# A change to a kernel

A Trainium2 kernel in raw Bass. Each change is traced through the code before it is run; then its result is given, and at the end why.

## The inputs

From the reference program:

~~~python
kernel_name = 'mk_seq_preln_d1_jaxref_r4_237fb2'
~~~

The reference program's inputs, by name, type and shape:

~~~text
L0_attn_x: float32 [4, 1024, 256]
L0_attn_wq: float32 [256, 1024]
L0_attn_wk_down: float32 [256, 64]
L0_attn_wv_down: float32 [256, 64]
L0_attn_wk_up: float32 [32, 128]
L0_attn_wv_up: float32 [32, 128]
L0_attn_wo: float32 [1024, 256]
L0_ffn_attn_mask: bool [1024, 1024]
L0_ffn_Wg: float32 [256, 16]
L0_ffn_Wq: float32 [16, 256, 64]
L0_ffn_bq: float32 [16, 64]
L0_ffn_Wkv: float32 [16, 256, 128]
L0_ffn_bkv: float32 [16, 128]
L0_ffn_Wo: float32 [16, 64, 256]
L0_ffn_bo: float32 [256]
L0_ffn_ln_g: float32 [256]
L0_ffn_ln_b: float32 [256]
~~~

## The kernel

This version passes the check below. Parts that the changes do not touch are left out, as marked.

~~~python
from contextlib import ExitStack
import concourse.bass as bass
from concourse import mybir
B, T, D = 4, 1024, 256
NH, NKV, DH, DL = 8, 2, 128, 32
HG = NH // NKV
P = 128
TT = T // P
CH = 512
NC = T // CH
CT = CH // P
ND = D // P
KS = 3 * DL
KM = KS + 2
# ... lines 15 to 17 left out
TILES = [(c, kt) for c in range(NC) for kt in range(CT * (c + 1))]
NE = len(TILES)
# ... lines 20 to 40 left out
MX = mx_units()
NMX = len(MX)
MX_C0 = sum(u[0] < CT for u in MX)
# ... lines 44 to 57 left out
FIRST, MID, LAST = 0, 1, 2
# ... lines 59 to 69 left out
USES_AT = {
    FIRST: [WINDOW0_FIRST, WINDOW1],
    MID: [WINDOW0, WINDOW1],
    LAST: [without(WINDOW0, "xT0", "xT1", "xT2", "xT3", "k0", "k1", "qa0", "qa1"),
           without(WINDOW1, "qb0", "qb1", "v", "m0")],
}
USES_END = ["sum1", "sT1", "rT1", "f2", "f3"]
NORM1_AT = [(e, part) for e in range(4) for part in (0, 2)]
POOL_AT = {1: [("clear", 1), ("clear", 2), ("add", 1, 0, 2)],
           3: [("clear", 3), ("add", 1, 2, HG), ("add", 3, 0, HG)],
           5: [("add", 5, 0, HG)],
# ... lines 81 to 88 stand in the diff
    with ExitStack() as ctx:
        def sb(name, shape, dtype=F):
            return ctx.enter_context(nc.sbuf_tensor(name, shape, dtype))
        def ps(name, shape, dtype=F):
            return ctx.enter_context(nc.psum_tensor(name, shape, dtype))
        def sem(name):
            return ctx.enter_context(nc.semaphore(name))
        ident = sb("ident", [P, P])
# ... lines 97 to 100 left out
        lng = sb("lng", [P, D])
        lnb = sb("lnb", [P, D])
# ... lines 103 to 108 left out
        xn = sb("xn", [P, TT, D])
# ... lines 110 to 115 left out
        qs = [sb(f"qs{g}", [KM, NC, HG, CH], R) for g in range(NKV)]
        ks = [sb(f"ks{g}", [KM, T], R) for g in range(NKV)]
        v = [sb(f"v{g}", [P, TT, DL]) for g in range(NKV)]
        pr = sb("pr", [P, 8, HG, CH])
        u_raw = sb("u_raw", [P, CH])
        s_raw = sb("s_raw", [P, CH])
        r_q = sb("r_q", [P, CT, HG])
        r_wide = sb("r_wide", [P, CT, HG, DL])
# ... lines 124 to 139 stand in the diff
        wo_in = pr[:, 1, :, :].rearrange("p a b -> p (a b)").rearrange("p (h n) -> p h n", h=NH)
        wqT = pr[:, 2, :, :].rearrange("p a b -> p (a b)").rearrange("p (h n) -> p h n", h=NH)
        mx_ps = [ps(f"mx_ps{i}", [P, 2 * CH]) for i in range(2)]
        st_ps = [ps(f"st_ps{i}", [P, CH]) for i in range(2)]
        u_ps = ps("u_ps", [P, CH])
        sh_ps = ps("sh_ps", [P, CH])
        start_ps = [sh_ps, st_ps[0], st_ps[1], u_ps]
# ... lines 147 to 150 left out
        x0_in = [sem(f"x0_in{i}") for i in range(2 * NC)]
        x_in = [sem(f"x_in{b}") for b in range(1, B)]
        const_step = sem("const_step")
        consts_ready = sem("consts_ready")
        sh_full = sem("sh_full")
        sh_read = sem("sh_read")
        start_read = [sem(f"start_read{i}") for i in range(4)]
# ... lines 158 to 164 stand in the diff
        exp_done = sem("exp_done")
        diag_done = sem("diag_done")
        pair_done = sem("pair_done")
# ... lines 168 to 172 left out
        qstack_in = [[sem(f"qstack_in{g}{c}") for c in range(NC)] for g in range(NKV)]
        kstack_in = [[sem(f"kstack_in{g}{c}") for c in range(NC)] for g in range(NKV)]
        stats_step = sem("stats_step")
# ... lines 176 to 189 stand in the diff
        def wait_apart(eng, *waits):
# ... lines 191 to 197 stand in the diff
            return w * (NE // 2) + (PAIRS_AHEAD + pairs)
# ... lines 199 to 205 stand in the diff
            if isinstance(b, int) and b == 0:
                return 0
            return (b - 1) * uses_of(MID) + uses_of(FIRST)
        def start_bank(name):
            return start_ps[USES_START.index(name) % len(start_ps)]
        def start_sem(name):
            return start_read[USES_START.index(name) % len(start_ps)]
        def start_full(name):
            return USES_START.index(name) + 1
        def wait_start(eng, name):
            eng.wait_ge(start_sem(name), USES_START.index(name) // len(start_ps) + 1)
        def sh_fills(n):
            return n + (len(USES_START) + 1)
        def use_no(b, g, kind, name):
# ... lines 220 to 230 stand in the diff
            for i in range(2 * NC):
                sp.dma_start(x[:, 0, 2 * i:2 * i + 2, :],
                             x_d[0].rearrange("(i t p) d -> i p t d", t=2, p=P)[i]).then_inc(x0_in[i], 16)
            sp.dma_start(wo_in, wo_d.rearrange("(h p) n -> p h n", p=P)).then_inc(wo_loaded, 16)
            def load_x(b):
                sp.dma_start(x[:, b, :, :], x_d[b].rearrange("(t p) d -> p t d", p=P)).then_inc(x_in[b - 1], 16)
            def stack_hi(nb, *pieces):
                for kind, g, c in pieces:
                    s = slice(c * CH, (c + 1) * CH)
                    if kind == "k":
                        sp.wait_ge(hi_ready, nb * 6 + (1, 3)[c])
                        for piece in (0, 2):
                            sp.dma_start(ks[g][piece * DL:(piece + 1) * DL, s].bitcast(F),
                                         k_hi[g * DL:(g + 1) * DL, s].bitcast(F)).then_inc(kstack_in[g][c], 16)
                    else:
                        sp.wait_ge(hi_ready, nb * 6 + ((2, 4), (5, 6))[g][c])
# ... lines 247 to 259 left out
            wait_start(sp, "k0")
            stack_lo(("k", 0, 0))
            wait_start(sp, "qa0")
            stack_lo(("q", 0, 0))
            stack_hi(0, ("k", 0, 1), ("q", 0, 1))
            wait_start(sp, "k1")
            stack_lo(("k", 0, 1))
            wait_start(sp, "qa1")
# ... lines 268 to 270 left out
            wait_start(sp, "qb0")
            stack_lo(("k", 1, 0), ("q", 1, 0))
            stack_hi(0, ("k", 1, 1), ("q", 1, 1))
            wait_start(sp, "qb1")
            stack_lo(("k", 1, 1), ("q", 1, 1))
            sp.dma_start(lng[:, :], lng_d[None, :].to_broadcast([P, D])).then_inc(ln_in, 16)
            sp.dma_start(lnb[:, :], lnb_d[None, :].to_broadcast([P, D])).then_inc(ln_in, 16)
            for b in range(2, B):
# ... lines 279 to 287 stand in the diff
                stack_lo(("k", 0, 0))
                sp.wait_ge(sh_read, use_no(b, 0, kind, "qa0") + 1)
                stack_lo(("q", 0, 0))
                sp.wait_ge(st_full, w * NST + NST)
                stack_hi(b + 1, ("k", 0, 1), ("q", 0, 1))
                sp.wait_ge(sh_read, use_no(b, 0, kind, "k1") + 1)
# ... lines 294 to 299 stand in the diff
                stack_lo(("q", 1, 0), ("k", 1, 0))
                sp.wait_ge(st_full, w * NST + 2 * NST)
# ... lines 302 to 316 stand in the diff
        @block.tensor
        def _(pe):
            def shared(n):
                if isinstance(n, int) and n == 0:
                    wait_start(pe, USES_START[(len(USES_START) - 1) // 4 * 4])
                else:
                    pe.wait_ge(sh_read, n)
# ... lines 324 to 327 left out
            def st(w, g, n):
# ... lines 329 to 332 left out
                if n == 0 or ST[n - 1][0] != e:
                    if kt == 0:
                        pe.wait_ge(rows_in, w * 64 + 32 * (c + 1))
# ... lines 336 to 339 left out
            def mx(w, bb, g, n):
# ... lines 341 to 351 left out
                bank = mx_ps[n % 2]
                together = max(1, CH // pitch) if own else 1
                for i0 in range(0, nh, together):
                    heads = range(i0, i0 + together)
                    for i in heads:
                        last = nc.tensor.matmul(bank[:, i * pitch:i * pitch + width],
                                                qs[g][0:KS, t // CT, h0 + i, t % CT * P:(t % CT + 1) * P],
                                                ks[g][0:KS, k0:k0 + width], start=i == i0, stop=not own)
                    if own:
                        diagonals = bank[:, i0 * pitch:(i0 + together) * pitch].rearrange(
                            "p (h k) -> p h k", h=together)[:, :, width - P:width]
                        last = nc.tensor.matmul(diagonals, ident_r[:, :], mask_r[:, 0:together, :], start=False, stop=True)
                last.then_inc(mx_full, 1)
            def pv(w, g, e):
# ... lines 366 to 376 left out
                for h in range(HG):
                    last = nc.tensor.matmul(u_ps[h * DL:(h + 1) * DL, off:CH], v[g][:, kt, :],
                                            pr[:, slot, h, off:CH], start=kt == 0, stop=kt == CT * (c + 1) - 1)
                last.then_inc(pv_done, 1)
            def sums(w, c):
                pairs = [e for e in range(0, NE, 2) if TILES[e][0] == c]
                for e in pairs:
                    off = first_query(*TILES[e])
                    pe.wait_ge(pair_done, pair_count(w, e // 2 + 1))
                    for h in range(HG):
                        last = nc.tensor.matmul(sh_ps[h * DL:(h + 1) * DL, off:CH], ones[:, :],
                                                pr[:, e // 2, h, off:CH], start=e == pairs[0], stop=e == pairs[-1])
                return last
            def fill(name, n, w, wn, nb):
                bank = sh_ps
                if n is None:
                    starting(name)
                    bank = start_bank(name)
# ... lines 395 to 398 left out
                if kind == "xT":
                    pe.wait_ge(xn_ready, nb * TT + (2 * c + 2))
                    for i in range(2):
                        for d in range(ND):
                            j = 2 * i + d
                            last = nc.tensor.transpose(bank[:, j * P:(j + 1) * P],
                                                       xn[:, 2 * c + i, d * P:(d + 1) * P], ident[:, :])
                elif kind == "k":
# ... lines 407 to 410 left out
                    for d in range(ND):
                        last = nc.tensor.matmul(bank[0:NKV * DL, :], wkd[:, d, :],
                                                xnT[:, d, c * CH:(c + 1) * CH], start=d == 0, stop=d == ND - 1)
                elif kind in ("qa", "qb"):
                    if n is None:
                        wait_start(pe, "wq0" if kind == "qa" else "wq1")
                    for d in range(ND):
                        gq = 0 if kind == "qa" else 1
                        last = nc.tensor.matmul(bank[:, :], wqk[:, d, gq * P:(gq + 1) * P],
                                                xnT[:, d, c * CH:(c + 1) * CH], start=d == 0, stop=d == ND - 1)
                elif kind == "v":
                    for t in range(TT):
                        for d in range(ND):
                            last = nc.tensor.matmul(bank[:, t * NKV * DL:(t + 1) * NKV * DL],
# ... lines 425 to 434 stand in the diff
                    for t in range(CT):
                        last = nc.tensor.transpose(bank[:, t * P:(t + 1) * P], s_raw[:, t * P:(t + 1) * P],
                                                   ident[:, :])
                elif kind == "rT":
                    pe.wait_ge(wide_ready, w * NC + (1 - c))
                    for t in range(CT):
                        last = nc.tensor.transpose(bank[:, t * P:(t + 1) * P],
                                                   r_wide[:, t, :, :].rearrange("p h l -> p (h l)"), ident[:, :])
                else:
# ... lines 444 to 447 left out
                    for i in range(2):
                        t = 2 * c + i
                        for gg in range(NKV):
                            last = nc.tensor.matmul(bank[:, i * D:(i + 1) * D], uT[gg][:, t * P:(t + 1) * P],
                                                    wvo[:, gg, :], start=gg == 0, stop=gg == NKV - 1)
                last.then_inc(sh_full, 1)
            pe.sem_inc(pv_done, PV_AHEAD)
            def fold(name):
# ... lines 456 to 459 left out
                for d in range(ND):
                    for h in range(HG):
                        last = nc.tensor.matmul(start_bank(name)[:, (d * HG + h) * DL:(d * HG + h + 1) * DL],
# ... lines 463 to 465 left out
            for name in USES_START:
# ... lines 467 to 474 left out
                elif name == "wo":
                    starting("wo")
                    pe.wait_ge(wo_loaded, 16)
                    for h in range(NH):
                        gg, j = h // HG, h % HG
                        last = nc.tensor.matmul(start_bank("wo")[j * DL:(j + 1) * DL, gg * D:(gg + 1) * D],
# ... lines 481 to 489 left out
            def batch(b, kind):
                for g in range(NKV):
                    w = b * 2 + g
                    wn = b * 2 + (g + 1)
                    no_m = kind == LAST and g == 1
                    for e in range(NE):
                        units = list(range(ST_END[e - 1], ST_END[e])) if e else []
                        after = []
                        if e == NE - 1 and not no_m:
                            after = list(range(ST_END[0]))
                        beside = mx_beside(kind, g, e)
                        names = USES_AT[kind][g][e]
                        for part in range(4):
                            if units:
                                st(w, g, units.pop(0))
                            elif after and part >= 2:
                                st(wn, 1 - g, after.pop(0))
                            if part == 1 and names[0]:
                                fill(names[0], use_no(b, g, kind, names[0]), w, wn, b + 1)
                            if part == 1 and e:
                                pv(w, g, e - 1)
                            for _ in range(mx_share(beside, part)):
                                ahead, n = beside.pop(0)
                                if ahead:
                                    mx(wn, b + g, 1 - g, n)
                                else:
                                    mx(w, b, g, n)
                            if part == 3 and names[1]:
                                fill(names[1], use_no(b, g, kind, names[1]), w, wn, b + 1)
                    if after:
                        st(wn, 1 - g, after.pop(0))
                    pv(w, g, NE - 1)
                    for n in after:
                        st(wn, 1 - g, n)
# ... lines 524 to 530 left out
        def _(act):
# ... lines 532 to 560 left out
            def read(name, n, w, g, nb):
                bank = sh_ps if n is not None else start_bank(name)
                done = sh_read if n is not None else start_sem(name)
# ... lines 564 to 572 left out
                if kind == "xT":
                    dst = xnT[:, :, 2 * c * P:2 * (c + 1) * P].rearrange("p d (i q) -> p i d q", i=2)
                    nc.scalar.activation(dst, bank[:, :].rearrange("p (i d q) -> p i d q", i=2, d=ND), ACT.Copy
                                         ).then_inc(done, 1)
# ... lines 577 to 582 left out
                elif kind in ("qa", "qb"):
# ... lines 584 to 587 left out
                    nc.scalar.activation(q_hi[:, c * CH:(c + 1) * CH], bank[:, :], ACT.Copy
                                         ).then_inc(hi_ready, 1)
                elif kind == "sum":
                    nc.scalar.activation(s_raw[:, :], bank[:, :], ACT.Copy).then_inc(done, 1)
                elif kind == "v":
                    if not (isinstance(nb, int) and nb == 0):
                        act.wait_ge(v_ready, nb * 2)
# ... lines 595 to 613 stand in the diff
            act.dma_start(wqT, wq_d).then_inc(wq_in, 16)
            def setup(name, dst, src):
                act.wait_ge(sh_full, start_full(name))
                nc.scalar.activation(dst, src, ACT.Copy).then_inc(start_sem(name), 1)
            for name in USES_START:
                if name[:2] == "wq":
                    g = int(name[-1])
                    setup(name, wqk[:, :, g * P:(g + 1) * P].rearrange("p d (l h) -> p d h l", h=HG),
# ... lines 622 to 630 left out
            def batch(b, kind):
                for g in range(NKV):
                    w = b * 2 + g
                    no_before = kind == FIRST and g == 0
                    sums = [None if no_before else sum0_before(b, g, kind),
                            None if no_before else use_no(b, g, kind, "sum1")]
                    for e in range(NE):
                        names = USES_AT[kind][g][e]
                        def read_use(name):
                            if name:
                                read(name, use_no(b, g, kind, name), w, g, b + 1)
                        if e:
                            many = ST_END[e] - ST_END[e - 1] > 2
                            exps(w, e, sums[TILES[e][0]], (lambda: read_use(names[0])) if many else None)
                            if not many:
                                read_use(names[0])
# ... lines 647 to 652 stand in the diff
                        exps(b * 2 + 2, 0, use_no(b, 1, kind, "sum0"))
                    copy_u(w, 1)
                    if g and kind != LAST:
                        act.wait_ge(sh_read, use_no(b, 1, kind, "v") + 1)
                        take_v()
            batch(0, FIRST)
            for b in range(1, B - 1):
                batch(b, MID)
# ... lines 661 to 690 stand in the diff
                last.then_inc(stats_step, 1)
                dve.wait_ge(stats_step, count)
                for t in tiles:
                    last = nc.vector.bn_aggr(mv1[:, b, t, :], st1[:, b, t, :])
                last.then_inc(stats_ready, 1)
# ... lines 696 to 698 left out
            def norm1_apply(bb, t):
                if bb and t == 0:
                    dve.wait_ge(rstd1_ready, NC + bb)
                nc.vector.tensor_scalar(xn[:, t, :], x[:, bb, t, :], mv1[:, bb, t, 0:1],
                                        rstd1[:, bb, t:t + 1], ALU.subtract, ALU.mult).then_inc(xn_ready, 1)
            def reciprocals(n):
                dve.wait_ge(sh_full, sh_fills(n))
                nc.vector.reciprocal(r_q[:, :, :], sh_ps[:, :].rearrange("p (t h l) -> p t h l", t=CT, h=HG)[:, :, :, 0]
                                     ).then_inc(sh_read, 1)
            def divide(w, g, c, n):
                dve.wait_ge(sh_full, sh_fills(n))
                dve.wait_ge(u_read, u_count(w, c + 1))
                nc.vector.tensor_tensor(uT[g][:, c * CH:(c + 1) * CH], sh_ps[:, :], u_raw[:, :], ALU.mult
                                        ).then_inc(sh_read, 1)
                dve.wait_ge(sh_read, n + 1)
                dve.sem_inc(u_ready, 1)
            def residual(b, j, n):
                dve.wait_ge(sh_full, sh_fills(n))
                two = x[:, b, 2 * j:2 * j + 2, :]
                nc.vector.tensor_tensor(two, sh_ps[:, :].rearrange("p (i d) -> p i d", i=2), two, ALU.add
                                        ).then_inc(sh_read, 1)
                wait_apart(dve, (sh_read, n + 1))
                for t in range(2 * j, 2 * j + 2):
                    last = nc.vector.bn_stats(st2[:, t % CT, :], x[:, b, t, :])
                if j % 2:
                    last.then_inc(ln_step, 1)
            def norm2_stats(steps):
                wait_apart(dve, (ln_step, steps + 1))
# ... lines 727 to 750 stand in the diff
                order = ["k0", "qa0", "k1", "qa1", "qb0", "qb1"]
                bank = sh_ps if n is not None else start_bank(name)
                done = sh_read if n is not None else start_sem(name)
                dve.wait_ge(sh_full, start_full(name) if n is None else sh_fills(n))
                dve.wait_ge(hi_ready, nb * len(order) + (order.index(name) + 1))
                s = slice(c * CH, (c + 1) * CH)
                if kind == "k":
                    nc.vector.tensor_tensor(k_lo[:, s], bank[0:NKV * DL, :], k_hi[:, s].bitcast(F), ALU.subtract
                                            ).then_inc(done, 1)
                else:
                    nc.vector.tensor_tensor(q_lo[:, s], bank[:, :], q_hi[:, s].bitcast(F), ALU.subtract
                                            ).then_inc(done, 1)
            dve.sem_inc(u_ready, U_AHEAD)
            dve.sem_inc(u_read, U_AHEAD)
# ... lines 765 to 768 left out
            for c in range(NC):
# ... lines 770 to 772 left out
                dve.wait_ge(rstd1_ready, c + 1)
                for t in range(c * CT, (c + 1) * CT):
                    norm1_apply(0, t)
            for name in USES_START:
# ... lines 777 to 795 stand in the diff
                    divide(w, g, 0, n)
                if name == "rT1":
                    divide(w - 1, 1 - g, 1, n)
# ... lines 799 to 805 stand in the diff
                    no_m = kind == LAST and g == 1
                    for e in range(NE):
                        units = mx_beside(kind, g, e)
                        here = list(units)
                        names = USES_AT[kind][g][e]
                        for part in range(4):
                            if part == 1 and names[0]:
                                use(names[0], b, g, kind)
                            for _ in range(mx_share(units, part)):
                                ahead, n = units.pop(0)
# ... lines 816 to 861 stand in the diff
            nc.gpsimd.affine_select(out=ident[:, :], in_=ident[:, :], compare_op=ALU.not_equal, fill=1.0, base=0,
                                    pattern=[[-1, P]], channel_multiplier=1).then_inc(const_step, 1)
            nc.gpsimd.affine_select(out=mask[:, :], in_=mask[:, :], compare_op=ALU.is_ge, fill=MASKED, base=0,
                                    pattern=[[-1, P]], channel_multiplier=1).then_inc(const_step, 1)
# ... lines 866 to 882 stand in the diff
                slot = e // 2 if e % 2 == 0 else 6 + (e // 2) % 2
                wait_apart(pool, (exp_done, w * NST + ST_END[e]))
                blk = pr[:, slot, :, off:off + P]
                nc.gpsimd.affine_select(out=blk, in_=blk, compare_op=ALU.is_ge, fill=0.0, base=0,
                                        pattern=[[0, HG], [1, P]], channel_multiplier=-1).then_inc(diag_done, 1)
            def pair(w, e, h0, h1):
# ... lines 889 to 891 left out
                if kt >= CT * c:
                    pool.wait_ge(diag_done, w * TT + (kt + 1))
# ... lines 894 to 896 left out
                last = nc.gpsimd.tensor_tensor(even, even, pr[:, 6 + (e // 2) % 2, h0:h1, off:CH], ALU.add)
                if h1 == HG:
# ... lines 899 to 911 stand in the diff
                powers = 0 if kind == FIRST else b * 2 - 1
                pows = NC + 1 + sum((i > 0) + (i + 2 < B) + 1 for i in range(b))
                for g in range(NKV):
                    w = b * 2 + g
                    for e in range(1, NE):
                        for what, tile, *heads in POOL_AT.get(e, []):
                            if what == "add":
                                pair(w, tile, *heads)
                            elif tile < NE:
# ... lines 921 to 939 stand in the diff
                batch(b, MID)
            powers, pows = batch(B - 1, LAST)
            rsqrt2(powers + 1, pows + 1)
            add_bias(B - 1, 1, USES_ALL + len(USES_END))
# ... lines 944 to 962 left out
~~~

## The check

Each version is built for the chip and then run in the instruction-level simulator with its race detector on. The run must end, and the outputs must be finite and agree with the reference within bounds. A version can fail by a data race, a semaphore race, a deadlock, NaN or inf, wrong values, a read of memory that it has not written, or a refusal by the build. The simulator fills memory that was never written with NaN and refuses most reads of bytes that still belong to an earlier tile.

## Change 1, to the kernel above

~~~diff
--- before.py
+++ after.py
@@ -81,8 +81,11 @@
            7: [("clear", 8), ("add", 7, 0, 2)],
            9: [("clear", 9), ("add", 7, 2, HG)],
            11: [("clear", 10), ("add", 9, 0, 2), ("clear", 11), ("add", 9, 2, HG), ("clear", NE), ("add", 11, 0, HG)]}
-APPLY0, APPLY0_END = 10, 1
-APPLY1 = 7
+HALF0_AT, HALF1_AT = 1, 8
+SCALE0_AT, SCALE1_AT = 2, 9
+ADD0_AT, ADD1_AT = 3, 10
+RSQRT1_AT, BIAS1_AT = 6, 7
+RSQRT0_AT, BIAS0_AT = 9, 11
 def program(nc, x_d, wq_d, wkd_d, wvd_d, up_d, wo_d, lng_d, lnb_d, out_d):
     F, R = mybir.dt.float32, mybir.dt.float32r
     ACT, ALU, AX = mybir.ActivationFunctionType, mybir.AluOpType, mybir.AxisListType
@@ -124,16 +127,20 @@
         uT = [sb(f"uT{g}", [P, T]) for g in range(NKV)]
         mx_part = sb("mx_part", [P, NC, 2, HG, CT])
         mx_all = sb("mx_all", [P, HG, CT])
-        mx_split = sb("mx_split", [P, 2, HG, CT], R)
-        mx_row = sb("mx_row", [2 * HG * CT, P], R)
+        mx_hi = sb("mx_hi", [HG * CT, P], R)
+        mx_lo = sb("mx_lo", [HG * CT, P], R)
         st1 = sb("st1", [P, B, TT, 6])
         mv1 = sb("mv1", [P, B, TT, 2])
         var1 = sb("var1", [P, TT])
+        neg = sb("neg", [P, TT])
+        neg2 = sb("neg2", [P, CT])
         rstd1 = sb("rstd1", [P, B, TT])
+        shift1 = sb("shift1", [P, B, TT])
         st2 = sb("st2", [P, CT, 6])
         mv2 = sb("mv2", [P, CT, 2])
         var2 = sb("var2", [P, CT])
         rstd2 = sb("rstd2", [P, CT])
+        shift2 = sb("shift2", [P, CT])
         x1b = sb("x1b", [P, CT, D])
         y = sb("y", [P, CT, D])
         mask = y[:, 0, 0:P]
@@ -158,7 +165,7 @@
         hi_ready = sem("hi_ready")
         mx_full = sem("mx_full")
         mx_free = sem("mx_free")
-        mx_step = sem("mx_step")
+        mx_hi_ready = sem("mx_hi_ready")
         max_ready = sem("max_ready")
         rows_in = sem("rows_in")
         st_full = sem("st_full")
@@ -176,14 +183,18 @@
         stats_ready = sem("stats_ready")
         pool_step = sem("pool_step")
         rstd1_ready = sem("rstd1_ready")
+        shift1_ready = sem("shift1_ready")
+        shift2_ready = sem("shift2_ready")
+        half_ready = sem("half_ready")
+        y_step = sem("y_step")
         ln_step = sem("ln_step")
         var_ready = sem("var_ready")
         rstd_ready = sem("rstd_ready")
         xn_ready = sem("xn_ready")
         x1_ready = sem("x1_ready")
-        x1b_ready = sem("x1b_ready")
         y_ready = sem("y_ready")
         out_done = sem("out_done")
+        x1b_ready = sem("x1b_ready")
         carrier = sem("carrier")
         def flat(table):
             return [name for e in range(NE) for name in table[e] if name]
@@ -191,7 +202,7 @@
             for s, v in waits:
                 eng.wait_ge(s, v)
                 eng.sem_inc(carrier, 1)
-        PV_AHEAD, PAIRS_AHEAD, U_AHEAD, Y_AHEAD = 3, 2, 1, 1
+        PV_AHEAD, PAIRS_AHEAD, U_AHEAD = 3, 2, 1
         def pv_count(w, tiles):
             return w * NE + (PV_AHEAD + tiles)
         def pair_count(w, pairs):
@@ -199,7 +210,7 @@
         def u_count(w, chunks):
             return w * NC + (U_AHEAD + chunks)
         def y_count(b, chunks):
-            return b * NC + (Y_AHEAD + chunks)
+            return b * NC + chunks
         def uses_of(kind):
             return sum(len(flat(USES_AT[kind][g])) for g in range(NKV))
         def uses_before(b):
@@ -220,11 +231,17 @@
             before = len(flat(USES_AT[kind][0])) if g else 0
             return uses_before(b) + (before + flat(USES_AT[kind][g]).index(name))
         USES_ALL = uses_before(B - 1) + uses_of(LAST)
+        def m0_use(w):
+            b, g = divmod(w - 1, NKV)
+            return use_no(b, g, FIRST if b == 0 else LAST if b == B - 1 else MID, "m0")
         def sum0_before(b, g, kind):
             if g:
                 return use_no(b, 0, kind, "sum0")
             names = flat(USES_AT[MID][1])
             return uses_before(b) - (len(names) - names.index("sum0"))
+        def row_of(w, c, part):
+            return (qs[w % NKV][KS + part:KS + part + 1, c, :, :].rearrange("p h q -> p (h q)")
+                    .rearrange("p (r q) -> p r q", q=P).bitcast(F))
         block = ctx.enter_context(nc.Block())
         @block.sync
         def _(sp):
@@ -279,9 +296,14 @@
                 load_x(b)
             def batch(b, kind):
                 w = b * 2
+                put_rows(w, 1, use_no(b, 0, kind, "m1"))
                 if kind != FIRST:
                     put(b - 1, 0)
+                put_rows(w + 1, 0, use_no(b, 0, kind, "m0"))
+                if kind == LAST:
                     put(b - 1, 1)
+                    put_rows(w + 1, 1, use_no(b, 1, kind, "m1"))
+                    return
                 sp.wait_ge(st_full, w * NST + ST_END[7])
                 stack_hi(b + 1, ("k", 0, 0), ("q", 0, 0))
                 sp.wait_ge(sh_read, use_no(b, 0, kind, "k0") + 1)
@@ -294,6 +316,10 @@
                 stack_lo(("k", 0, 1))
                 sp.wait_ge(sh_read, use_no(b, 0, kind, "qa1") + 1)
                 stack_lo(("q", 0, 1))
+                if kind != FIRST:
+                    put(b - 1, 1)
+                put_rows(w + 1, 1, use_no(b, 1, kind, "m1"))
+                put_rows(w + 2, 0, use_no(b, 1, kind, "m0"))
                 sp.wait_ge(st_full, w * NST + (NST + ST_END[7]))
                 stack_hi(b + 1, ("q", 1, 0), ("k", 1, 0))
                 sp.wait_ge(sh_read, use_no(b, 1, kind, "qb0") + 1)
@@ -302,15 +328,23 @@
                 stack_hi(b + 1, ("q", 1, 1), ("k", 1, 1))
                 sp.wait_ge(sh_read, use_no(b, 1, kind, "qb1") + 1)
                 stack_lo(("q", 1, 1), ("k", 1, 1))
+            def put_rows(w, c, n):
+                sp.wait_ge(mx_hi_ready, w * NC + c + 1)
+                sp.dma_start(row_of(w, c, 0), mx_hi[:, :].bitcast(F)).then_inc(rows_in, 16)
+                if n is None:
+                    wait_start(sp, "m0")
+                else:
+                    sp.wait_ge(sh_read, n + 1)
+                sp.dma_start(row_of(w, c, 1), mx_lo[:, :].bitcast(F)).then_inc(rows_in, 16)
             def put(b, c):
-                wait_apart(sp, (y_ready, y_count(b, c + 1)))
+                sp.wait_ge(y_ready, y_count(b, c + 1))
                 sp.dma_start(out_d.rearrange("b (c t p) d -> b c p t d", c=NC, p=P)[b, c], y[:, :, :]
                              ).then_inc(out_done, 16)
+            put_rows(0, 0, None)
             batch(0, FIRST)
             for b in range(1, B - 1):
                 batch(b, MID)
-            put(B - 2, 0)
-            put(B - 2, 1)
+            batch(B - 1, LAST)
             put(B - 1, 0)
             put(B - 1, 1)
             sp.wait_ge(out_done, 16 * y_count(B, 0))
@@ -425,10 +459,13 @@
                                                     xnT[:, d, t * P:(t + 1) * P], wvd[:, d, :],
                                                     start=d == 0, stop=d == ND - 1)
                 elif kind == "m":
-                    pe.wait_ge(max_ready, wn * NC + 1 if c == 0 else w * NC + 2)
-                    last = nc.tensor.transpose(bank[0:2 * HG * CT, 0:P],
-                                               mx_split[:, :, :, :].rearrange("p a h t -> p (a h t)").bitcast(F),
-                                               ident[:, :])
+                    if c == 0:
+                        pe.wait_ge(mx_free, wn * NMX + MX_C0)
+                        m = mx_part[:, 0, 1, :, :]
+                    else:
+                        pe.wait_ge(max_ready, w + 1)
+                        m = mx_all[:, :, :]
+                    last = nc.tensor.transpose(bank[0:HG * CT, 0:P], m.rearrange("p h t -> p (h t)"), ident[:, :])
                 elif kind == "sum":
                     last = sums(w - c, c)
                 elif kind == "sT":
@@ -595,19 +632,23 @@
                     nc.scalar.activation(v_both[:, :, :].rearrange("p t n -> p (t n)"), bank[:, :], ACT.Copy
                                          ).then_inc(done, 1)
                 else:
-                    wm, gm = (w + 1, 1 - g) if c == 0 else (w, g)
-                    if not (isinstance(wm, int) and wm == 0 and c == 0):
+                    wm = w + 1 if c == 0 else w
+                    if not (wm == 0 and c == 0):
                         act.wait_ge(rows_in, wm * 64 + 32 * c)
-                    nc.scalar.activation(mx_row[:, :], bank[0:2 * HG * CT, 0:P], ACT.Copy).then_inc(done, 1)
-                    if n is None:
-                        wait_start(act, name)
-                    else:
-                        act.wait_ge(sh_read, n + 1)
-                    for part in range(2):
-                        act.dma_start(qs[gm][KS + part:KS + part + 1, c, :, :].rearrange("p h q -> p (h q)")
-                                      .rearrange("p (r q) -> p r q", q=P).bitcast(F),
-                                      mx_row[part * HG * CT:(part + 1) * HG * CT, :].bitcast(F)
-                                      ).then_inc(rows_in, 16)
+                    nc.scalar.activation(mx_hi[:, :], bank[0:HG * CT, 0:P], ACT.Copy, scale=-1.0).then_inc(mx_hi_ready, 1)
+            def normal(b, t):
+                if t == 0:
+                    act.wait_ge(shift1_ready, NC + b)
+                nc.scalar.activation(xn[:, t, :], x[:, b, t, :], ACT.Identity, bias=shift1[:, b, t:t + 1],
+                                     scale=rstd1[:, b, t:t + 1]).then_inc(xn_ready, 1)
+            def half(b, c):
+                act.wait_ge(shift2_ready, b * NC + c + 1)
+                if b or c:
+                    act.wait_ge(out_done, 16 * (b * NC + c))
+                for t in range(CT):
+                    last = nc.scalar.activation(y[:, t, :], x[:, b, c * CT + t, :], ACT.Identity, bias=shift2[:, t:t + 1],
+                                                scale=rstd2[:, t:t + 1])
+                last.then_inc(half_ready, 1)
             act.dma_start(wkd[:, :, :], wkd_d.rearrange("(c p) n -> p c n", p=P)).then_inc(weights_in, 16)
             act.dma_start(wvd[:, :, :], wvd_d.rearrange("(c p) n -> p c n", p=P)).then_inc(weights_in, 16)
             act.dma_start(upT[:, :, :], up_d).then_inc(weights_in, 16)
@@ -647,6 +688,13 @@
                         if e == CT:
                             copy_u(w, 0)
                         read_use(names[1])
+                        if g == 0 and e < 4 and kind != LAST:
+                            normal(b + 1, 2 * e)
+                            normal(b + 1, 2 * e + 1)
+                        if g == 1 and kind == LAST and e == NE - 1:
+                            half(b, 0)
+                        if g == 0 and kind != FIRST and e in (HALF0_AT, HALF1_AT):
+                            half(b - 1, (HALF0_AT, HALF1_AT).index(e))
                     if g == 0:
                         exps(b * 2 + 1, 0, use_no(b, 0, kind, "sum0"))
                     elif kind != LAST:
@@ -661,30 +709,32 @@
             batch(B - 1, LAST)
             read("sum1", USES_ALL, 0, 0, 0)
             read("sT1", USES_ALL + 1, 0, 0, 0)
+            half(B - 1, 1)
         @block.vector
         def _(dve):
             def maxima(w, n):
                 t, h0, nh, own, width = MX[n]
                 pitch = 2 * CH // nh if width * nh > CH else width
+                if n == 0 and w:
+                    dve.wait_ge(sh_full, start_full("m0") if w == 1 else sh_fills(m0_use(w - 1)))
                 dve.wait_ge(mx_full, w * NMX + (n + 1))
                 nc.vector.tensor_reduce(mx_part[:, t // CT, own, h0:h0 + nh, t % CT],
                                         mx_ps[n % 2][:, 0:nh * pitch].rearrange("p (h k) -> p h k", h=nh)[:, :, 0:width],
                                         AX.X, ALU.max).then_inc(mx_free, 1)
-            def split_max(w, c, uses_done):
-                dve.wait_ge(mx_free, w * NMX + (NMX if c else MX_C0))
-                if not (isinstance(uses_done, int) and uses_done == 0):
+            def both_max(w, uses_done):
+                dve.wait_ge(mx_free, w * NMX + NMX)
+                if uses_done:
                     dve.wait_ge(sh_full, uses_done)
-                m = mx_part[:, 0, 1, :, :]
-                if c:
-                    nc.vector.tensor_tensor(mx_all[:, :, :], mx_part[:, 1, 0, :, :], mx_part[:, 1, 1, :, :], ALU.max
-                                            ).then_inc(mx_step, 1)
-                    dve.wait_ge(mx_step, w * 3 + 2)
-                    m = mx_all[:, :, :]
-                nc.vector.tensor_scalar(mx_split[:, 0, :, :], m, -1.0, None, ALU.mult).then_inc(mx_step, 1)
-                dve.wait_ge(mx_step, w * 3 + (3 if c else 1))
-                nc.vector.scalar_tensor_tensor(out=mx_split[:, 1, :, :], in0=m, scalar=-1.0,
-                                               in1=mx_split[:, 0, :, :].bitcast(F), op0=ALU.mult, op1=ALU.subtract
-                                               ).then_inc(max_ready, 1)
+                nc.vector.tensor_reduce(mx_all[:, :, :].rearrange("p h t -> p (h t)"),
+                                        mx_part[:, 1, :, :, :].rearrange("p o h t -> p (h t) o"), AX.X, ALU.max
+                                        ).then_inc(max_ready, 1)
+            def low_max(w, c, n):
+                bank = sh_ps if n is not None else start_bank("m0")
+                done = sh_read if n is not None else start_sem("m0")
+                dve.wait_ge(sh_full, start_full("m0") if n is None else sh_fills(n))
+                dve.wait_ge(mx_hi_ready, w * NC + c + 1)
+                nc.vector.scalar_tensor_tensor(out=mx_lo[:, :], in0=bank[0:HG * CT, 0:P], scalar=-1.0,
+                                               in1=mx_hi[:, :].bitcast(F), op0=ALU.mult, op1=ALU.subtract).then_inc(done, 1)
             def norm1_stats(b, tiles, count):
                 for t in tiles:
                     last = nc.vector.bn_stats(st1[:, b, t, :], x[:, b, t, :])
@@ -727,24 +777,16 @@
                 for t in range(CT):
                     last = nc.vector.bn_aggr(mv2[:, t, :], st2[:, t, :])
                 last.then_inc(var_ready, 1)
-            def norm2_apply(b, c, powers, steps, t, last_half):
-                if not last_half:
-                    if t == 0:
-                        dve.wait_ge(out_done, y_count(b, c) * 16)
-                        dve.wait_ge(var_ready, powers)
-                    last = nc.vector.scalar_tensor_tensor(out=y[:, t, :], in0=x[:, b, c * CT + t, :], scalar=mv2[:, t, 0:1],
-                                                          in1=lng[:, :], op0=ALU.subtract, op1=ALU.mult)
-                    if t == CT - 1:
-                        last.then_inc(ln_step, 1)
-                    return
-                if t == 0:
-                    dve.wait_ge(ln_step, steps + 2)
-                    dve.wait_ge(rstd_ready, powers)
-                    dve.wait_ge(x1b_ready, b * NC + (c + 1))
-                last = nc.vector.scalar_tensor_tensor(out=y[:, t, :], in0=y[:, t, :], scalar=rstd2[:, t:t + 1],
-                                                      in1=x1b[:, t, :], op0=ALU.mult, op1=ALU.add)
-                if t == CT - 1:
-                    last.then_inc(y_ready, 1)
+            def finish(b, c):
+                dve.wait_ge(half_ready, b * NC + c + 1)
+                dve.wait_ge(x1b_ready, c + 1)
+                for t in range(CT):
+                    last = nc.vector.tensor_tensor(y[:, t, :], y[:, t, :], lng[:, :], ALU.mult)
+                last.then_inc(y_step, 1)
+                dve.wait_ge(y_step, b * NC + c + 1)
+                for t in range(CT):
+                    last = nc.vector.tensor_tensor(y[:, t, :], y[:, t, :], x1b[:, t, :], ALU.add)
+                last.then_inc(y_ready, 1)
             def low(name, n, nb):
                 c = int(name[-1])
                 kind = name.rstrip("0123456789")
@@ -777,19 +819,23 @@
                 if name == "v":
                     for i in range(MX_C0):
                         maxima(0, i)
-                    split_max(0, 0, 0)
                 if name == "wo":
                     for i in range(MX_C0, MX_C0 + MX_EARLY):
                         maxima(0, i)
                 if name[0] in "kq":
                     low(name, None, 0)
+                if name == "m0":
+                    low_max(0, 0, None)
             stats_of(1)
             dve.wait_ge(ln_in, 2 * 16)
             def use(name, b, g, kind):
                 n = use_no(b, g, kind, name)
                 w = b * 2 + g
+                wn = w + 1
                 if name[0] in "kq":
                     low(name, n, b + 1)
+                if name[0] == "m":
+                    low_max(wn if name == "m0" else w, int(name[-1]), n)
                 if name[:2] == "sT":
                     reciprocals(n)
                 if name == "rT0":
@@ -799,7 +845,7 @@
                 if name[0] == "f":
                     residual(b - int(name[1]) // 2, int(name[1]), n)
             def batch(b, kind):
-                steps, powers = (0, 0) if kind == FIRST else (b * 4 - 2, b * 2 - 1)
+                steps = 0 if kind == FIRST else b * 2 - 1
                 for g in range(NKV):
                     w = b * 2 + g
                     wn = b * 2 + (g + 1)
@@ -816,46 +862,30 @@
                                 maxima(wn if ahead else w, n)
                             if part == 3 and names[1]:
                                 use(names[1], b, g, kind)
-                            if g == 0 and e == APPLY0_END and kind != FIRST:
-                                norm2_apply(b - 1, 0, powers, steps - 2, part, True)
-                            if g == 0 and e in (APPLY1, APPLY1 + 1) and kind != FIRST:
-                                norm2_apply(b - 1, 1, powers + 1, steps, part, e > APPLY1)
-                            if g == 1 and e == APPLY0:
-                                norm2_apply(b, 0, powers + 1, steps, part, False)
-                            if g == 0 and kind != LAST and (e, part) in NORM1_AT:
-                                norm1_apply(b + 1, NORM1_AT.index((e, part)))
                         if (0, NMX - 1) in here:
-                            split_max(w, 1, start_full("m0"))
-                        if (1, MX_C0 - 1) in here:
-                            split_max(wn, 0, sh_fills(use_no(b, g, kind, "m1")))
+                            both_max(w, 0)
                         if (1, NMX - 1) in here:
-                            split_max(wn, 1, sh_fills(use_no(b, g, kind, "m0")))
+                            both_max(wn, sh_fills(use_no(b, g, kind, "m1")))
                         if ("f3" if g == 0 else "f1") in USES_AT[kind][g][e]:
                             norm2_stats(steps)
+                            steps += 1
                         if g == 1 and e == 1 and b + 2 < B:
                             stats_of(b + 2)
-                        if (g == 0 and e == APPLY1 + 1 and kind != FIRST) or (g == 1 and e == APPLY0):
-                            steps, powers = steps + 2, powers + 1
-                return steps, powers
+                return steps
             batch(0, FIRST)
             for b in range(1, B - 1):
                 batch(b, MID)
-            steps, powers = batch(B - 1, LAST)
+            steps = batch(B - 1, LAST)
             reciprocals(USES_ALL + 1)
             divide(2 * B - 1, 1, 1, USES_ALL + 2)
-            for t in range(CT):
-                norm2_apply(B - 1, 0, powers, steps - 2, t, True)
+            finish(B - 1, 0)
             residual(B - 1, 2, USES_ALL + 3)
             residual(B - 1, 3, USES_ALL + 4)
             norm2_stats(steps)
-            for last_half in (False, True):
-                for t in range(CT):
-                    norm2_apply(B - 1, 1, powers + 1, steps, t, last_half)
+            finish(B - 1, 1)
         @block.gpsimd
         def _(pool):
             pool.sem_inc(pair_done, PAIRS_AHEAD)
-            pool.sem_inc(y_ready, Y_AHEAD)
-            pool.sem_inc(out_done, 16 * Y_AHEAD)
             nc.gpsimd.memset(ident[:, :], 0.0).then_inc(const_step, 1)
             nc.gpsimd.memset(mask[:, :], 0.0).then_inc(const_step, 1)
             pool.wait_ge(const_step, 2)
@@ -866,17 +896,29 @@
             pool.wait_ge(const_step, 4)
             nc.gpsimd.tensor_copy(ident_r[:, :], ident[:, :])
             nc.gpsimd.tensor_copy(mask_r[:, :, :], mask[:, None, :].to_broadcast([P, HG, P])).then_inc(consts_ready, 1)
-            def rsqrt1(b, t0, t1, count, step):
+            def rsqrt1(b, t0, t1, count, step, step1):
                 pool.wait_ge(stats_ready, count)
+                if step1 > 1:
+                    pool.wait_ge(shift1_ready, step1 - 1)
+                nc.gpsimd.tensor_scalar(neg[:, t0:t1], mv1[:, b, t0:t1, 0], -1.0, None, ALU.mult)
                 nc.gpsimd.tensor_scalar(var1[:, t0:t1], mv1[:, b, t0:t1, 1], EPS, None, ALU.add).then_inc(pool_step, 1)
                 pool.wait_ge(pool_step, step)
                 nc.gpsimd.tensor_tensor(rstd1[:, b, t0:t1], var1[:, t0:t1], minus_half[:, t0:t1], ALU.pow
                                         ).then_inc(rstd1_ready, 1)
+                pool.wait_ge(rstd1_ready, step1)
+                nc.gpsimd.tensor_tensor(shift1[:, b, t0:t1], neg[:, t0:t1], rstd1[:, b, t0:t1], ALU.mult
+                                        ).then_inc(shift1_ready, 1)
             def rsqrt2(count, step):
                 pool.wait_ge(var_ready, count)
+                if count > 1:
+                    pool.wait_ge(shift2_ready, count - 1)
+                    pool.wait_ge(half_ready, count - 1)
+                nc.gpsimd.tensor_scalar(neg2[:, :], mv2[:, :, 0], -1.0, None, ALU.mult)
                 nc.gpsimd.tensor_scalar(var2[:, :], mv2[:, :, 1], 1.0 + EPS, EPS * EPS, ALU.mult, ALU.add).then_inc(pool_step, 1)
                 pool.wait_ge(pool_step, step)
                 nc.gpsimd.tensor_tensor(rstd2[:, :], var2[:, :], minus_half[:, 0:CT], ALU.pow).then_inc(rstd_ready, 1)
+                pool.wait_ge(rstd_ready, count)
+                nc.gpsimd.tensor_tensor(shift2[:, :], neg2[:, :], rstd2[:, :], ALU.mult).then_inc(shift2_ready, 1)
             def diagonal(w, e):
                 c, kt = TILES[e]
                 off = first_query(c, kt)
@@ -899,13 +941,23 @@
                     last.then_inc(pair_done, 1)
             def add_bias(b, c, reads):
                 pool.wait_ge(sh_read, reads)
-                pool.wait_ge(y_ready, y_count(b, c))
-                nc.gpsimd.tensor_tensor(x1b[:, :, :], x[:, b, c * CT:(c + 1) * CT, :], lnb[:, None, :].to_broadcast([P, CT, D]), ALU.add
-                                        ).then_inc(x1b_ready, 1)
+                if b * NC + c >= 2 * B - 1:
+                    pool.wait_ge(y_ready, b * NC + c)
+                last = nc.gpsimd.tensor_tensor(x1b[:, :, :], x[:, b, c * CT:(c + 1) * CT, :],
+                                               lnb[:, None, :].to_broadcast([P, CT, D]), ALU.add)
+                if b == B - 1:
+                    last.then_inc(x1b_ready, 1)
+            def scale_half(b, c):
+                pool.wait_ge(half_ready, b * NC + c + 1)
+                nc.gpsimd.tensor_tensor(y[:, :, :], y[:, :, :], lng[:, None, :].to_broadcast([P, CT, D]), ALU.mult
+                                        ).then_inc(y_step, 1)
+            def add_half(b, c):
+                pool.wait_ge(y_step, b * NC + c + 1)
+                nc.gpsimd.tensor_tensor(y[:, :, :], y[:, :, :], x1b[:, :, :], ALU.add).then_inc(y_ready, 1)
             pool.wait_ge(consts_ready, 2)
             for c in range(NC):
-                rsqrt1(0, c * CT, (c + 1) * CT, 2 * c + 2, c + 1)
-            rsqrt1(1, 0, TT, 2 * NC + 1, NC + 1)
+                rsqrt1(0, c * CT, (c + 1) * CT, 2 * c + 2, c + 1, c + 1)
+            rsqrt1(1, 0, TT, 2 * NC + 1, NC + 1, NC + 1)
             pool.wait_ge(ln_in, 2 * 16)
             diagonal(0, 0)
             def batch(b, kind):
@@ -921,19 +973,31 @@
                                 diagonal(w, tile)
                             elif not (kind == LAST and g == 1):
                                 diagonal(b * 2 + (g + 1), 0)
-                        if g == 0 and "f3" in USES_AT[kind][g][e]:
-                            pows += 1
-                            rsqrt2(powers + 1, pows)
-                            add_bias(b - 1, 1, use_no(b, g, kind, "f3") + 1)
-                            powers = powers + 1
-                        if g == 1 and e == 2 and b + 2 < B:
-                            pows += 1
-                            rsqrt1(b + 2, 0, TT, 2 * NC + b + 2, pows)
-                    if g:
-                        pows += 1
-                        rsqrt2(powers + 1, pows)
-                        powers = powers + 1
-                        add_bias(b, 0, use_no(b, g, kind, "f1") + 1)
+                        if g == 0 and kind != FIRST:
+                            if e == SCALE0_AT:
+                                scale_half(b - 1, 0)
+                            if e == ADD0_AT:
+                                add_half(b - 1, 0)
+                            if e == RSQRT1_AT:
+                                pows += 1
+                                powers += 1
+                                rsqrt2(powers, pows)
+                            if e == BIAS1_AT:
+                                add_bias(b - 1, 1, use_no(b, g, kind, "f3") + 1)
+                            if e == SCALE1_AT:
+                                scale_half(b - 1, 1)
+                            if e == ADD1_AT:
+                                add_half(b - 1, 1)
+                        if g == 1:
+                            if e == 2 and b + 2 < B:
+                                pows += 1
+                                rsqrt1(b + 2, 0, TT, 2 * NC + b + 2, pows, NC + b + 2)
+                            if e == RSQRT0_AT:
+                                pows += 1
+                                powers += 1
+                                rsqrt2(powers, pows)
+                            if e == BIAS0_AT:
+                                add_bias(b, 0, use_no(b, g, kind, "f1") + 1)
                 return powers, pows
             batch(0, FIRST)
             for b in range(1, B - 1):
~~~

### Trace

1. The hunks in order.
 - Slot constants: the APPLY values become HALF/SCALE/ADD/RSQRT/BIAS values of `e`.
 - Buffers: `mx_split` and `mx_row` become `mx_hi` and `mx_lo`, [16, 128] each. `neg`, `neg2`, `shift1`, `shift2` are new.
 - Semaphores: `mx_step` goes. `mx_hi_ready`, `shift1_ready`, `shift2_ready`, `half_ready`, `y_step` come in. `Y_AHEAD` goes and `y_count` loses its offset.
 - Helpers `m0_use` and `row_of`.
 - SP: `put_rows` takes over the maxima-row DMAs, `put` moves, and `batch(B - 1, LAST)` now runs.
 - PE: kind "m" transposes `mx_part` or `mx_all` directly.
 - ACT: "m" writes `mx_hi`; `normal` writes `xn`; `half` writes `y`.
 - DVE: `both_max`, `low_max` and `finish` replace `split_max` and `norm2_apply`.
 - Pool: shifts are computed; `scale_half` and `add_half` are new; `add_bias` changes.

2. Space and operands. Per partition, `mx_hi` plus `mx_lo` is 1024 bytes against 512 + 128 before, and the small tables add about 192 bytes. The growth is small and the whole total cannot be formed. `ACT.Identity` takes [P,1] bias and scale, which ACTIVATE allows. `low_max` has one PSUM input and one SBUF input, both from partition 0. Pool touches only SBUF. `both_max` reduces [P,16,2] to [P,16]. These are legal.

3. Maxima into PE. For `m0`, PE waits `mx_free, wn * NMX + MX_C0`, so chunk 0 is written. Can DVE overwrite `mx_part[:,0]` before PE reads it? `maxima(w, 0)` waits on the previous m0: w = 1 uses `start_full("m0")`; w = 2 uses `m0_use(1)`, with divmod(0,2) = (0,0); w = 7 uses `m0_use(6)`, with (2,1). Each names the fill for w-1. For `m1`, `max_ready` rises once per w, so `w + 1` fits. `mx_all` is rewritten only after `sh_fills(use_no(b, g, kind, "m1"))`. This closes.

4. Who may overwrite `mx_hi` and `mx_lo`? Each (w,c) gives 32 to `rows_in`. ACT waits `wm * 64 + 32 * c`, which is the full count of all earlier rows, before writing `mx_hi`. DVE waits `mx_hi_ready, w * NC + c + 1` before `mx_lo`, so it inherits that order. Both DMAs of one row share a semaphore, but consumers wait for the full 32, and no next DMA starts before ACT has seen it. The Trainium skill warns that only a full count means landed data; these are full counts.

5. The `sh_ps` release. ACT reads the bank and increments `mx_hi_ready`; DVE waits for that, reads, and then increments `done`. The two reads of one bank are ordered, and PE gets the bank after both. Old `qs` row readers: PE issues the m transpose after the w-2 score matmuls, so the DMA follows them.

6. SP order. At start `put_rows(0, 0, None)` comes after the qb1 stack. Does a start fill depend on rows 0? That would need a `st` inside the start loop; the lines around it are left out. In a middle batch SP runs rows (w,1), put(b-1,0), rows (w+1,0), the window-0 stacks, put(b-1,1), rows (w+1,1), rows (w+2,0), then the window-1 stacks. ACT's m order is the same sequence: (w,1), (w+1,0), (w+1,1), (w+2,0). put(b-1,1) needs Pool's `e` = 10 of g = 0, which precedes the window-1 needs. No cycle appears in the printed lines.

7. `normal` on ACT. `shift1_ready` reads 1, 2 at start, 3 for batch 1, 4 and 5 for batches 2 and 3; the wait `NC + b` gives 3, 4, 5. `xn_ready`: DVE's 8 are all met by the start xT fills before ACT's batch-0 increments. Old `xn` readers: PE's transposes were evacuated by ACT itself. A question stays about ACT order: `normal` for e comes after `read_use(names[1])`, so an xT fill placed in the same slot as its tiles would lock. The window tables are left out. `NORM1_AT` had the tiles ready at parts 0 and 2 of the same `e`, so only an xT in the last part of that `e` would suffer.

8. Pool shifts. `neg` precedes the `var1` instruction whose `pool_step` is awaited, so it is complete by the multiply. `shift1_ready, step1 - 1` guards its reuse. In `rsqrt2`, `half_ready, count - 1` guards `rstd2` and `shift2`. Counts: batch 0 ends at powers 1; batch 1 starts at 2·1-1 = 1 and reaches 2, 3; LAST ends at 7; the tail uses 8. `pows`: 3 at start, 5 after batch 0, matching the sum for b = 1.

9. `mv2`. DVE no longer waits on `rstd_ready`. Can `bn_aggr` for the next half overwrite `mv2` before Pool reads it? After RSQRT0 at g = 1, e = 9, Pool makes the pair sums at e = 11; `sum1` waits `pair_done`, and f3 depends on that sum. After RSQRT1 at g = 0, e = 6, Pool makes the g = 1 pairs for `sum0`, which f1 needs. In the tail, `sum1` again covers count 7. The lost wait is replaced by these chains.

10. Can Pool block? RSQRT1 at e = 6 waits for f3. The old DVE waited `var_ready` at APPLY1 = 7, on the engine that produces it, so f3 stands at e 6 or earlier. Until then PE needs no clear beyond tile 3; clear 8 at e = 7 serves `pv` of tile 8, issued at e = 9. RSQRT0 at 9 waits for f1, which the old APPLY0 = 10 put at 9 or earlier; clear 8 is already done. No cycle.

11. `y`. `half(b,c)` waits `out_done, 16 * (b * NC + c)`, so the previous store has fully landed. Its alias `mask` was read by Pool before `shift2_ready`. Scale waits `half_ready`, add waits `y_step`, put waits `y_ready`. `half(b-1,1)` at e = 8 needs put(b-1,0), which SP issues after row (w,1) and Pool's e = 3 work. For b = 3, c = 0 ACT waits 96, the six earlier stores. `finish` makes `y_step` 7 and 8, and Pool made 1 to 6.

12. `x1b`. `add_half` follows `scale_half`'s awaited `y_step`, issued after `add_bias`, so the biased data is complete. Reuse: `add_bias(b-1,1)` at e = 7 follows `add_half` at e = 3, and the `pool_step` wait at e = 6 lies between. `add_bias(b,0)` at g = 1, e = 11 follows `add_half(b-1,1)`, with RSQRT0's `pool_step` between. The last one waits `y_ready` 7, which DVE's `finish(3,0)` supplies. `x1b_ready` counts 1 and 2 in LAST only, as `finish` expects.

13. DVE steps. `ln_step` now rises only in `residual`. Batch 0 waits 1, batch 1 starts at 1 and waits 2 and 3, LAST starts at 5 and waits 6 and 7, and the tail waits 8. The values are x·rstd − mean·rstd, the same normalisation as before.

14. Weighing. No printed line gives a race or a wrong count. The remaining risk is a deadlock through in-order ACT or SP, where the fill tables and the start loop are left out. The riskiest new access is DVE's overwrite of `mv2` without a wait on Pool; `pe.wait_ge(pair_done, ...)` in `sums` closes it. The forecast is a pass.

Verdict before the run: it passes the check (chance of passing: 73 in 100).

### Result

The version passed the check. It also gave the right result on a Trainium2 chip.

## Why change 1 passed

A near version failed with a data race:

~~~text
RaceCondition: Single-core race (core 0)
READ(x1b) without proper synchronization with prior op WRITE(x1b) which is Pool instruction #214, but this READ is only synchronized with Pool instructions through #213.
Prior Instruction I-5548 :  PL TensorTensor wait:S[sh_read]>=107 out=[dt.float32@x1b_set:[[1024, 128], [1, 1024]]] in=[dt.float32@x_set+6144:[[8192, 128], [1, 1024]], dt.float32@lnb_set:[[256, 128], [0, 4], [1, 256]]] op=AluOpType.add  update:S[x1b_ready]++1
Current Instruction I-4953 : DVE TensorTensor wait:S[y_step]>=7 out=[dt.float32@y_set:[[1024, 128], [1, 256]]] in=[dt.float32@y_set:[[1024, 128], [1, 256]], dt.float32@x1b_set:[[1024, 128], [1, 256]]] op=AluOpType.add 
~~~

From that version to this one:

~~~diff
--- before.py
+++ after.py
@@ -780,4 +780,5 @@
             def finish(b, c):
                 dve.wait_ge(half_ready, b * NC + c + 1)
+                dve.wait_ge(x1b_ready, c + 1)
                 for t in range(CT):
                     last = nc.vector.tensor_tensor(y[:, t, :], y[:, t, :], lng[:, :], ALU.mult)
@@ -882,5 +883,4 @@
             residual(B - 1, 3, USES_ALL + 4)
             norm2_stats(steps)
-            dve.wait_ge(x1b_ready, 1)
             finish(B - 1, 1)
         @block.gpsimd
~~~

The easiest place to break is `x1b` in the tail. In batches 0 to 2 Pool writes `x1b` in `add_bias` and reads it in `add_half`, with the awaited `y_step` of `scale_half` between. For batch 3 DVE takes over the read in `finish`, so the order must cross engines. `dve.wait_ge(x1b_ready, c + 1)` supplies it: 1 for `add_bias(3, 0)`, 2 for `add_bias(3, 1)`, the only two that increment.

The near version had no such wait before `finish(B - 1, 0)`. Its message names that pair: I-5548 reads `x_set+6144`, which is 3·2048, chunk 0 of batch 3. I-4953 waits `y_step` 7 = 3·2 + 0 + 1. Pool's compute instruction just before that bias add is the pair add of tile 11, which DVE already follows through `pair_done`, the `sum1` fill and `reciprocals`; that likely explains synchronization through #213 only. Its late wait for 1 would also have been met by the first add, leaving the second `finish` unordered (not run).

In the other direction, `pool.wait_ge(y_ready, b * NC + c)` holds the last bias add until `finish(3, 0)` has raised 7. The rule is from code and message: a read on another engine needs a wait reached only after the write. The Trainium skill likewise says engines synchronize only through semaphores.

The trace in hindsight. The forecast was right. Step 12 decided it: `x1b_ready` counts 1 and 2 as `finish` expects, and `y_ready` 7 guards reuse. Step 14 ranked `mv2` as the riskiest access, while the near run exposed the `x1b` read.

Step 7 is false in "only an xT in the last part of that `e` would suffer": for `e` above 0 ACT runs both `read_use(names[0])` and `read_use(names[1])` before `normal`, so an xT needing those tiles in either slot would lock.

Steps 6 and 7 left start-loop and window-table doubts to left-out lines; the pass settles that neither deadlocks in this version. Step 5's claim about old `qs` readers rested partly on left-out `st` lines.

To carry over. When a change leaves the reader of a shared buffer on another engine than its writer for only the last batch, check that each such read waits on the count of its own write, and that the next overwrite waits for that read.
